# A change to a kernel

A Trainium2 kernel in raw Bass. Each change is traced through the code before it is run; then its result is given, and at the end why.

## The inputs

From the reference program:

~~~python
kernel_name = 'mk_conv_preact_d1_conv_nchw256_988218'
_drawn_inputs = setup_inputs
def setup_inputs(seed: int = 0):
    np.random.seed(seed)
    _w = jnp.asarray
    def _rec_inputs():
        import jax
        import jax.numpy as jnp
        _gk = jax.random.key(seed)
        x = -0.000125 + 0.9999 * jax.random.normal(jax.random.fold_in(_gk, 1), (8, 256, 128, 128), jnp.float32)
        return x
    x = _rec_inputs()
    def _L0_conv_setup():
        import jax, jax.numpy as jnp
        import numpy as np
        B, C, H, W = (8, 256, 128, 128)
        HEADS = 16
        HEADC = C // HEADS
        EPS = 1e-05
        def _layernorm(x, w, b):
            mean = jnp.mean(x, axis=-1, keepdims=True)
            std = jnp.std(x, axis=-1, keepdims=True, ddof=1)
            return (x - mean) / (std + EPS) * w + b
        key = jax.random.key(seed)
        k1, k2 = jax.random.split(key)
        x = jax.random.normal(k1, (B, C, H, W), dtype=jnp.float32)
        w_qkv = jax.random.normal(k2, (3 * C, C), dtype=jnp.float32) * (1.0 / np.sqrt(C))
        b_qkv = jnp.zeros((3 * C,), dtype=jnp.float32)
        kln_w = jnp.ones((HEADS, HEADC), dtype=jnp.float32)
        kln_b = jnp.zeros((HEADS, HEADC), dtype=jnp.float32)
        vln_w = jnp.ones((HEADS, HEADC), dtype=jnp.float32)
        vln_b = jnp.zeros((HEADS, HEADC), dtype=jnp.float32)
        return {'x': x, 'w_qkv': w_qkv, 'b_qkv': b_qkv, 'kln_w': kln_w, 'kln_b': kln_b, 'vln_w': vln_w, 'vln_b': vln_b}
    _L0_conv_all = _L0_conv_setup()
    _L0_conv_in = {k: v for k, v in _L0_conv_all.items() if k in ('w_qkv', 'b_qkv', 'kln_w', 'kln_b', 'vln_w', 'vln_b', )}
    del _L0_conv_all
    return {
        "x": x,
        "L0_conv_w_qkv": _L0_conv_in["w_qkv"],
        "L0_conv_b_qkv": _L0_conv_in["b_qkv"],
        "L0_conv_kln_w": _L0_conv_in["kln_w"],
        "L0_conv_kln_b": _L0_conv_in["kln_b"],
        "L0_conv_vln_w": _L0_conv_in["vln_w"],
        "L0_conv_vln_b": _L0_conv_in["vln_b"],
    }
def setup_inputs(seed=0):
    import zlib
    import numpy as np
    out = dict(_drawn_inputs(seed))
    spreads = {'L0_conv_b_qkv': (0.0, 0.1),
     'L0_conv_kln_w': (1.0, 0.2),
     'L0_conv_kln_b': (0.0, 0.1),
     'L0_conv_vln_w': (1.0, 0.2),
     'L0_conv_vln_b': (0.0, 0.1)}
    factors = {}
    for name, (base, spread) in spreads.items():
        noise = np.random.default_rng([zlib.crc32(name.encode()), seed]).standard_normal(out[name].shape)
        drawn = base * np.exp(spread * noise) if base else spread * noise
        out[name] = jnp.asarray(drawn.astype(out[name].dtype))
    for name, factor in factors.items():
        out[name] = (out[name] * factor).astype(out[name].dtype)
    return out
~~~

## The kernel

This version passes the check below. Parts that the changes do not touch are left out, as marked.

~~~python
from contextlib import ExitStack
import concourse.bass as bass
from concourse import mybir
B, C, H, W = 8, 256, 128, 128
N = H * W
HEADS, D = 16, 16
J = D - 1
P = 128
HALVES = C // P
NG = 32
GROUP = C // NG
# ... lines 12 to 36 stand in the diff
bf16 = mybir.dt.bfloat16
ALU = mybir.AluOpType
ACT = mybir.ActivationFunctionType
AX = mybir.AxisListType
RMAX = bass.bass_isa.ReduceOp.max
def build(nc, x, w_qkv, b_qkv, kln_w, kln_b, vln_w, vln_b, consts, out):
    x_v = x.rearrange("b (a p) h w -> b p a (h w)", p=P)
    out_v = out.rearrange("b (a p) h w -> b p a (h w)", p=P)
    ctx = ExitStack()
    with ctx:
        def sb(name, shape, dt):
# ... lines 48 to 59 stand in the diff
        w_hi = sb("w_hi", [P, HALVES, KV], fp16)
        w_lo = sb("w_lo", [P, HALVES, KV], fp16)
# ... lines 62 to 73 stand in the diff
        dev = sb("dev", [P, HALVES], fp32)
        dev2 = sb("dev2", [P, HALVES], fp32)
        gmean = sb("gmean", [P, HALVES], fp32)
        gvar = sb("gvar", [P, HALVES], fp32)
        std = sb("std", [P, HALVES], fp32)
# ... lines 79 to 90 stand in the diff
        klb = setup_room(PAIR, PAIRS)
        lk = setup_room(PAIR, PAIRS * 32).rearrange("p (t n) -> p t n", t=PAIRS)
        vlw = setup_room(P, C)
        vlb = setup_room(P, C)
        wmax = setup_room(P, HALVES * 32).rearrange("p (a n) -> p a n", a=HALVES)
# ... lines 96 to 108 stand in the diff
        setup_cleared = sem("setup_cleared")
        setup_w = sem("setup_w")
        setup_g = sem("setup_g")
        setup_lk = sem("setup_lk")
# ... lines 113 to 122 stand in the diff
        std_ready = sem("std_ready")
        normed = sem("normed")
        hi_ready = sem("hi_ready")
        split_ready = sem("split_ready")
        projected = sem("projected")
# ... lines 128 to 134 left out
        s_ready = sem("s_ready")
        u_prod = sem("u_prod")
# ... lines 137 to 154 stand in the diff
            body(B - 1, False)
        def blocks(eng, body):
            body(0, True, False)
            with eng.Fori(1, BLOCKS - 1) as k:
                body(k, False, False)
# ... lines 160 to 166 stand in the diff
                sp.dma_start(vlw, vln_w.rearrange("(one h) d -> one (h d)", one=1).to_broadcast([P, C])).then_inc(consts_in, 16)
                sp.dma_start(vlb, vln_b.rearrange("(one h) d -> one (h d)", one=1).to_broadcast([P, C])).then_inc(consts_in, 16)
                sp.wait_ge(setup_cleared, 1)
                for row in range(2):
# ... lines 171 to 225 stand in the diff
                nc.gpsimd.tensor_tensor(s16, sigma[:, j % 4, :, :],
                                        eps_h[:, None, :].to_broadcast([P, GT, 2 * HEADS]),
                                        ALU.add).then_inc(pool_sig, 1)
                pool.wait_ge(pool_sig, n + 1)
                nc.gpsimd.tensor_tensor(sig_kv[:, j % 4, :, :], kv[:, j % 4, :, 0:HEADS, J],
# ... lines 231 to 237 stand in the diff
                        sigmas(n0 + j, j)
# ... lines 239 to 266 stand in the diff
                def body(k, first, last):
                    n0 = (b * BLOCKS + k) * STEPS
                    for j in range(STEPS):
                        n = n0 + j
                        z = prod[:, 2 * (j % 2):2 * (j % 2) + 2, 0:KV]
                        act.wait_ge(projected, n + 1)
                        if not (first and j < 2):
                            act.wait_ge(summed, n - 1)
                        nc.scalar.activation(
                            scratch[:, j % 2, 0:GT * KV].rearrange("p (t n) -> p t n", t=GT), z,
                            ACT.Square).then_inc(squared, 1)
                        if not (first and j < 4):
                            act.wait_ge(kv_done, n - 3)
                        nc.scalar.activation(
# ... lines 281 to 287 stand in the diff
                            if q < QUARTERS:
                                highs(b, k, q, not first)
# ... lines 290 to 309 stand in the diff
            images(act, image)
        @block.vector
        def _(dve):
            count = [0, 0]
            def own(ins):
                count[1] += 1
                ins.then_inc(dve_step, 1)
# ... lines 317 to 334 stand in the diff
                own(dve.tensor_reduce(wmax[:, a, :], prod[:, a, 0:KV].rearrange("p (h j) -> p h j", j=J),
                                      AX.X, ALU.max, apply_absolute_value=True))
            own(dve.tensor_reduce(bmax, prod[0:3, 2, 0:KV].rearrange("p (h j) -> p h j", j=J),
                                  AX.X, ALU.max, apply_absolute_value=True))
# ... lines 339 to 349 stand in the diff
                                      alpha[:, :, None].to_broadcast([P, 2 * HEADS, J]), ALU.mult))
                own(dve.tensor_copy(w_hi[:, a, :], ws))
                own(dve.tensor_tensor(w_lo[:, a, :], ws, w_hi[:, a, :], ALU.subtract))
            own(dve.tensor_tensor(bs.rearrange("p (h j) -> p h j", j=J),
# ... lines 354 to 377 stand in the diff
                for a in range(HALVES):
                    ins = dve.bn_aggr(chan[:, a, :], stats[:, a, :, :])
                ins.then_inc(chan_ready, 1)
                dve.wait_ge(group_sum, 2 * b + 1)
                own(dve.tensor_copy(gmean[:, :], small[:, 0:HALVES]))
                own(dve.tensor_tensor(dev[:, :], chan[:, :, 0], gmean[:, :], ALU.subtract))
                own(dve.tensor_tensor(dev2[:, :], dev[:, :], dev[:, :], ALU.mult))
                dve.tensor_tensor(dev[:, :], dev2[:, :], chan[:, :, 1], ALU.add).then_inc(chan_ready, 1)
                dve.wait_ge(group_sum, 2 * b + 2)
                dve.tensor_scalar(gvar[:, :], small[:, 0:HALVES], GN_EPS, None, ALU.add).then_inc(var_ready, 1)
                dve.wait_ge(std_ready, b + 1)
                own(dve.reciprocal(rstd[:, :], std[:, :]))
# ... lines 390 to 405 stand in the diff
                dve.wait_ge(sig_kv_ready, n + 1)
                dve.reciprocal(kv[:, j % 4, :, HEADS:, J], kv[:, j % 4, :, 0:HEADS, J])
                dve.reciprocal(inv_kv[:, j % 4, :, :], sig_kv[:, j % 4, :, :]).then_inc(inv_ready, 1)
                dve.wait_ge(copied, n + 1)
                dve.wait_ge(inv_ready, n + 1)
                for t in range(GT):
# ... lines 412 to 420 stand in the diff
                count[0], count[1] = b * IMAGE_OWN + setup_steps, 0
                for q in range(3):
                    normalise(b, 0, q)
                def body(k, first, last):
                    n0 = (b * BLOCKS + k) * STEPS
                    for j in range(STEPS):
                        sum_squares(n0 + j, j)
                        if j == 0:
                            normalise(b, k, 3)
                        elif j % SPQ == 0 and not last:
                            normalise(b, k + 1, j // SPQ - 1)
# ... lines 432 to 466 stand in the diff
                    o = prod[:, a, 0:KV].rearrange("p (v x) -> p v x", v=2)[:, :, 30 * t:30 * t + 30]
                    pe.matmul(o, wt[:, t, a * P:(a + 1) * P], hel, start=True, stop=True)
                o = prod[0:3, 2, 0:KV].rearrange("p (v x) -> p v x", v=2)[:, :, 30 * t:30 * t + 30]
                ins = pe.matmul(o, b3[:, t, :], hel, start=True, stop=True)
            ins.then_inc(setup_w, 1)
            for t in range(PAIRS):
# ... lines 473 to 480 stand in the diff
                pe.wait_ge(chan_ready, 2 * b + 2)
                pe.matmul(small[:, 0:HALVES], avg, dev[:, :], start=True, stop=True).then_inc(group_sum, 1)
            def accumulate(n, j, start, stop):
                pe.wait_ge(v_scaled, n + 1)
                for t in range(GT):
                    for g in range(2):
                        ins = pe.matmul(acc[:, g, 0:P],
                                        kv[:, j % 4, t, 8 * g:8 * g + 8, :],
                                        kv[:, j % 4, t, HEADS + 8 * g:HEADS + 8 * g + 8, :],
                                        start=start and t == 0, stop=stop and t == GT - 1,
                                        skip_group_check=True)
                ins.then_inc(kv_done, 1)
            def project(n, j):
                for t in range(GT):
                    o = prod[:, 2 * (j % 2) + t, 0:KV]
                    pe.matmul(o, ones_rows[:, :], bias_rows[:, :], start=True, stop=False)
                    tok = (j % SPQ) * GT * TILE + t * TILE
                    for a in range(HALVES):
                        hi = y_hi[:, j // SPQ, a, tok:tok + TILE]
                        lo = y_lo[:, j // SPQ, a, tok:tok + TILE]
                        pe.matmul(o, hi, w_hi[:, a, :], start=False, stop=False)
                        pe.matmul(o, hi, w_lo[:, a, :], start=False, stop=False)
# ... lines 503 to 515 stand in the diff
                        if not (first and j < 2):
                            accumulate(n0 + j - 2, (j - 2) % STEPS, first and j == 2, False)
                    if last:
                        accumulate(n0 + STEPS - 2, STEPS - 2, False, False)
                        accumulate(n0 + STEPS - 1, STEPS - 1, False, True)
                blocks(pe, body)
                pe.wait_ge(s_ready, b + 1)
                pe.wait_ge(copied, ISTEPS * (b + 1))
                for g in range(2):
                    ins = pe.matmul(prod[:, g, 0:C + 1], s_mat[:, g, :], g_mat[:, g, :], start=True, stop=True)
                ins.then_inc(u_prod, 1)
                pe.wait_ge(u_ready, b + 1)
                for g in range(2):
                    for a in range(HALVES):
                        pe.matmul(prod[:, 2, a * C + g * P:a * C + (g + 1) * P],
                                  u_mat[:, g, a * P:(a + 1) * P], l_mat[:, g, :], start=True, stop=True)
                for g in range(2):
# ... lines 533 to 552 stand in the diff
            group_stats(0)
            images(pe, image)
def _tables():
# ... lines 556 to 560 left out
    t = np.zeros((P, C_WIDTH))
    for h in range(2):
        for kind in range(2):
            r = 48 * h + 16 * (1 + kind)
            t[r:r + D, C_HEL + 30 * kind + J * h:C_HEL + 30 * kind + J * (h + 1)] = q
        t[48 * h:48 * h + D, C_QG + 16 * h:C_QG + 16 * h + J] = q
        t[48 * h:48 * h + D, C_EG + 16 * h + J] = 1.0
    for h in range(8):
        s = slice(16 * h, 16 * h + 16)
        t[16 * h:16 * h + J, C_QL + 16 * h:C_QL + 16 * h + 16] = q.T
        t[16 * h + J, C_EL + 16 * h:C_EL + 16 * h + 16] = 1.0
        t[s, C_MASK + 16 * h:C_MASK + 16 * h + 16] = 1.0 / N
    for g in range(P // GROUP):
        t[GROUP * g:GROUP * (g + 1), C_AVG + GROUP * g:C_AVG + GROUP * (g + 1)] = 1.0 / GROUP
# ... lines 575 to 596 left out
~~~

## The check

Each version is built for the chip and then run in the instruction-level simulator with its race detector on. The run must end, and the outputs must be finite and agree with the reference within bounds. A version can fail by a data race, a semaphore race, a deadlock, NaN or inf, wrong values, a read of memory that it has not written, or a refusal by the build. The simulator fills memory that was never written with NaN and refuses most reads of bytes that still belong to an earlier tile.

## Change 1, to the kernel above

~~~diff
--- before.py
+++ after.py
@@ -12,25 +12,32 @@
 PAIR = 2 * 3 * D
 PAIRS = HEADS // 2
 GN_EPS, LN_EPS = 1e-5, 1e-5
+SLOT = 1024
+ISLOTS = N // SLOT
+SLOTS = ISLOTS + 3
 BLOCK = 2048
+PARTS = BLOCK // SLOT
 BLOCKS = N // BLOCK
-SLOTS = BLOCKS + 1
 QTOK = 512
 QUARTERS = BLOCK // QTOK
+QPP = QUARTERS // PARTS
+IQ = QUARTERS * BLOCKS
 TILE = 128
 GT = 2
 STEPS = BLOCK // (TILE * GT)
 SPQ = STEPS // QUARTERS
 ISTEPS = STEPS * BLOCKS
 KV = 2 * HEADS * J
-UNITS = 4
-UTOK = BLOCK // 2
-IMAGE_OWN = 6
+UNITS = 2 * PARTS
+IU = UNITS * BLOCKS
+IMAGE_OWN = 8
 GRANT = 2
 Y_SCALE = 64.0
 W_SCALE = 1024.0
-C_HEL, C_QG, C_EG = 0, 60, 92
-C_QL, C_EL, C_MASK, C_AVG, C_E3 = 124, 252, 380, 508, 636
+M_SCALE = 1024.0
+TINY = 1e-30
+C_MASK, C_AVG, C_KEPT = 0, 128, 256
+C_HEL, C_QG, C_EG, C_QL, C_EL, C_E3 = 256, 316, 348, 380, 508, 636
 C_WIDTH = 640
 fp32 = mybir.dt.float32
 fp16 = mybir.dt.float16
@@ -48,12 +55,11 @@
             return ctx.enter_context(nc.sbuf_tensor(name, shape, dt))
         def sem(name):
             return ctx.enter_context(nc.semaphore(name))
-        ring = sb("ring", [P, SLOTS, HALVES, BLOCK], fp32)
+        ring = sb("ring", [P, SLOTS, HALVES, SLOT], fp32)
         y_hi = sb("y_hi", [P, QUARTERS, HALVES, QTOK], fp16)
         y_lo = sb("y_lo", [P, QUARTERS, HALVES, QTOK], fp16)
         kv = sb("kv", [P, 4, GT, 2 * HEADS, D], fp32)
-        scratch = sb("scratch", [P, 2, UTOK], fp32)
-        ssq = sb("ssq", [P, 4, GT, 2 * HEADS], fp32)
+        scratch = sb("scratch", [P, 2, SLOT], fp32)
         sigma = sb("sigma", [P, 4, GT, 2 * HEADS], fp32)
         sig_kv = sb("sig_kv", [P, 4, GT, HEADS], fp32)
         inv_kv = sb("inv_kv", [P, 4, GT, HEADS], fp32)
@@ -62,12 +68,19 @@
         bias_rows = sb("bias_rows", [P, KV], bf16)
         ones_rows = sb("ones_rows", [P, P], bf16)
         eps_h = sb("eps_h", [P, 2 * HEADS], fp32)
-        tab = sb("tab", [P, C_WIDTH], fp32)
+        tab = sb("tab", [P, C_KEPT], fp32)
         g_mat = sb("g_mat", [P, 2, C + 1], fp32)
         l_mat = sb("l_mat", [P, 2, P], fp32)
-        s_mat = sb("s_mat", [P, 2, P], fp32)
-        u_mat = sb("u_mat", [P, 2, C + 1], fp32)
-        m_mat = sb("m_mat", [P, HALVES, C], fp32)
+        kv_flat = kv[:, :, :, :, :].rearrange("p i t h j -> p (i t h j)")
+        s_mat = kv_flat[:, 0:2 * P].rearrange("p (g n) -> p g n", g=2)
+        u_mat = kv_flat[:, 1024:1024 + 2 * (C + 1)].rearrange("p (g n) -> p g n", g=2)
+        m_hi = sb("m_hi", [P, HALVES, C], fp16)
+        m_lo = sb("m_lo", [P, HALVES, C], fp16)
+        gl_max = sb("gl_max", [P, 4], fp32)
+        gl_scale = sb("gl_scale", [P, 4], fp32)
+        gl_inv = sb("gl_inv", [P, 4], fp32)
+        row_scale = sb("row_scale", [P, 2], fp32)
+        out_scale = sb("out_scale", [P, 2], fp32)
         shift = sb("shift", [P, HALVES], fp32)
         stats = sb("stats", [P, HALVES, N // 512, 6], fp32)
         chan = sb("chan", [P, HALVES, 2], fp32)
@@ -79,12 +92,13 @@
         rstd = sb("rstd", [P, HALVES], fp32)
         y_scale = sb("y_scale", [P, HALVES], fp32)
         x_scale = sb("x_scale", [P, HALVES], fp32)
-        room = ring[:, SLOTS - 1, :, :].rearrange("p a n -> p (a n)")
+        room = ring[:, SLOTS - 2:SLOTS, :, :].rearrange("p s a n -> p (s a n)")
         at = [0]
         def setup_room(rows, width):
             at[0] += width
-            assert at[0] <= HALVES * BLOCK
+            assert at[0] <= 2 * HALVES * SLOT
             return room[0:rows, at[0] - width:at[0]]
+        tab2 = setup_room(P, C_WIDTH - C_KEPT)
         wt = setup_room(PAIR, PAIRS * (C + 1)).rearrange("p (t n) -> p t n", t=PAIRS)
         b3 = setup_room(PAIR, PAIRS * 3).rearrange("p (t n) -> p t n", t=PAIRS)
         klw = setup_room(PAIR, PAIRS)
@@ -96,13 +110,14 @@
         bmax = setup_room(3, 32)
         amax = setup_room(P, 32)
         alpha = setup_room(P, 32)
-        ws = room[:, 0:KV]
-        bs = room[0:3, KV:2 * KV]
-        bpart = room[0:3, 2 * KV:3 * KV]
+        w0 = C_WIDTH - C_KEPT
+        ws = room[:, w0:w0 + KV]
+        bs = room[0:3, w0 + KV:w0 + 2 * KV]
+        bpart = room[0:3, w0 + 2 * KV:w0 + 3 * KV]
         prod = ctx.enter_context(nc.psum_tensor("prod", [P, 4, 512], fp32))
         acc = ctx.enter_context(nc.psum_tensor("acc", [P, 2, 512], fp32))
         small = ctx.enter_context(nc.psum_tensor("small", [P, 512], fp32))
-        hel = tab[0:PAIR, C_HEL:C_HEL + 60].rearrange("p (v x) -> p v x", v=2)
+        hel = tab2[0:PAIR, C_HEL - C_KEPT:C_HEL - C_KEPT + 60].rearrange("p (v x) -> p v x", v=2)
         avg = tab[:, C_AVG:C_AVG + P]
         mask = tab[:, C_MASK:C_MASK + P]
         consts_in = sem("consts_in")
@@ -113,10 +128,12 @@
         setup_amax = sem("setup_amax")
         setup_wmax = sem("setup_wmax")
         setup_b3 = sem("setup_b3")
+        setup_rows = sem("setup_rows")
+        setup_scale = sem("setup_scale")
         setup_done = sem("setup_done")
-        first_in = [sem(f"first_in{i}") for i in range(BLOCKS)]
-        refill_in = sem("refill_in")
-        stored = sem("stored")
+        first_in = [sem(f"first_in{i}") for i in range(ISLOTS)]
+        refill_in = [sem("refill_in_even"), sem("refill_in_odd")]
+        stored = [sem("stored_even"), sem("stored_odd")]
         chan_ready = sem("chan_ready")
         group_sum = sem("group_sum")
         var_ready = sem("var_ready")
@@ -137,18 +154,25 @@
         u_ready = sem("u_ready")
         m_prod = sem("m_prod")
         m_ready = sem("m_ready")
+        shift_ready = sem("shift_ready")
         mixed = sem("mixed")
-        evacuated = sem("evacuated")
+        shifted = sem("shifted")
         added = sem("added")
         pool_sig = sem("pool_sig")
         act_setup = sem("act_setup")
         inv_ready = sem("inv_ready")
         stats_done = sem("stats_done")
+        carried = {e.engine: sem(f"carried_{n}") for n, e in (("sp", nc.sync), ("act", nc.scalar), ("pool", nc.gpsimd))}
         dve_step = sem("dve_step")
         block = ctx.enter_context(nc.Block())
-        def y_block(g):
-            return ring[:, bass.ds(g % SLOTS, 1), :, :] if not isinstance(g, int) else \
-                ring[:, g % SLOTS:g % SLOTS + 1, :, :]
+        def slot(i):
+            return ring[:, i % SLOTS:i % SLOTS + 1, :, :] if isinstance(i, int) else \
+                ring[:, bass.ds(i % SLOTS, 1), :, :]
+        def quarter(b, k, q):
+            tok = (q % QPP) * QTOK
+            return slot((b * BLOCKS + k) * PARTS + q // QPP)[:, :, :, tok:tok + QTOK]
+        def settled(eng):
+            eng.sem_inc(carried[eng.engine], 1)
         def images(eng, body):
             with eng.Fori(0, B - 1) as b:
                 body(b, True)
@@ -160,7 +184,8 @@
             body(BLOCKS - 1, False, True)
         @block.sync
         def _(sp):
-            sp.dma_start(tab[:, :], consts).then_inc(consts_in, 16)
+            sp.dma_start(tab[:, :], consts[:, 0:C_KEPT]).then_inc(consts_in, 16)
+            sp.dma_start(tab2, consts[:, C_KEPT:]).then_inc(consts_in, 16)
             with nc.allow_non_contiguous_dma(reason="small parameters"):
                 sp.dma_start(wt[:, :, 0:C], w_qkv.rearrange("(t p) c -> p t c", p=PAIR)).then_inc(consts_in, 16)
                 sp.dma_start(wt[:, :, C:C + 1], b_qkv.rearrange("(t p one) -> p t one", p=PAIR, one=1)).then_inc(consts_in, 16)
@@ -171,55 +196,54 @@
                     q0 = row * 3 * D
                     sp.dma_start(klw[q0:q0 + D, :], kln_w.rearrange("(t r) d -> r d t", r=2)[row]).then_inc(consts_in, 16)
                     sp.dma_start(klb[q0:q0 + D, :], kln_b.rearrange("(t r) d -> r d t", r=2)[row]).then_inc(consts_in, 16)
-            for g in range(BLOCKS):
-                if g >= 3:
-                    sp.wait_ge(first_in[g - 3], 16)
-                sp.dma_start(ring[:, g, :, :], x_v[0, :, :, g * BLOCK:(g + 1) * BLOCK]).then_inc(first_in[g], 16)
+            for i in range(ISLOTS):
+                if i >= 4:
+                    sp.wait_ge(first_in[i - 4], 16)
+                sp.dma_start(ring[:, i, :, :], x_v[0, :, :, i * SLOT:(i + 1) * SLOT]).then_inc(first_in[i], 16)
+            sp.dma_start(ring[:, ISLOTS, :, :], x_v[1, :, :, 0:SLOT]).then_inc(refill_in[0], 16)
             sp.wait_ge(setup_done, 1)
-            sp.dma_start(ring[:, SLOTS - 1, :, :], x_v[1, :, :, 0:BLOCK]).then_inc(refill_in, 16)
-            def store(b, k, g):
-                o = sp.snap(b * (C * N) + k * BLOCK)
-                slot = sp.snap((g % SLOTS) * (HALVES * BLOCK))
-                sp.wait_ge(added, GRANT + UNITS * (g + 1))
-                sp.dma_start(block_at(out, o), slot_at(slot)).then_inc(stored, 16)
-            def refill(b, k, g):
-                o = sp.snap(b * (C * N) + k * BLOCK)
-                slot = sp.snap((g % SLOTS) * (HALVES * BLOCK))
-                sp.wait_ge(stored, 16 * (g + 1))
-                sp.wait_ge(refill_in, 16 * (g + 1))
-                sp.dma_start(slot_at(slot), block_at(x, o)).then_inc(refill_in, 16)
+            sp.dma_start(ring[:, ISLOTS + 1, :, :], x_v[1, :, :, SLOT:2 * SLOT]).then_inc(refill_in[1], 16)
             ring_flat = ring[:, :, :, :].rearrange("p s a n -> p (s a n)")
-            def slot_at(slot):
-                return ring_flat[:, bass.ds(slot, HALVES * BLOCK)].rearrange("p (a n) -> p a n", a=HALVES)
-            def block_at(t, o):
-                return bass.AP(tensor=t.tensor, offset=o, ap=[[N, P], [P * N, HALVES], [1, BLOCK]])
-            with sp.Fori(0, B - 2) as b:
-                with sp.Fori(0, BLOCKS - 1) as k:
-                    store(b, k, b * BLOCKS + k)
-                    refill(b + 1, k + 1, b * BLOCKS + k)
-                store(b, BLOCKS - 1, b * BLOCKS + BLOCKS - 1)
-                refill(b + 2, 0, b * BLOCKS + BLOCKS - 1)
-            b = B - 2
-            with sp.Fori(0, BLOCKS - 1) as k:
-                store(b, k, b * BLOCKS + k)
-                refill(b + 1, k + 1, b * BLOCKS + k)
-            store(b, BLOCKS - 1, b * BLOCKS + BLOCKS - 1)
-            b = B - 1
-            with sp.Fori(0, BLOCKS) as k:
-                store(b, k, b * BLOCKS + k)
-            sp.wait_ge(stored, 16 * B * BLOCKS)
+            def slot_at(i):
+                return ring_flat[:, bass.ds((i % SLOTS) * (HALVES * SLOT), HALVES * SLOT)]\
+                    .rearrange("p (a n) -> p a n", a=HALVES)
+            def tokens_at(t, pair, odd):
+                o = (pair // (ISLOTS // 2)) * (C * N) + (pair % (ISLOTS // 2)) * (2 * SLOT) + odd * SLOT
+                return bass.AP(tensor=t.tensor, offset=o, ap=[[N, P], [P * N, HALVES], [1, SLOT]])
+            def store(i, odd):
+                sp.wait_ge(added, GRANT + 4 * i + 2 * odd + 2)
+                settled(sp)
+                sp.dma_start(tokens_at(out, i, odd), slot_at(2 * i + odd)).then_inc(stored[odd], 16)
+            def refill(i, odd):
+                sp.wait_ge(stored[1 - odd], 16 * (i - ISLOTS // 2))
+                sp.wait_ge(refill_in[odd], 16 * (i - ISLOTS // 2))
+                settled(sp)
+                sp.dma_start(slot_at(2 * i + odd), tokens_at(x, i, odd)).then_inc(refill_in[odd], 16)
+            with sp.Fori(0, (B - 1) * ISLOTS // 2 - 1) as i:
+                store(i, 0)
+                refill(i + ISLOTS // 2 + 1, 0)
+                store(i, 1)
+                refill(i + ISLOTS // 2 + 1, 1)
+            with sp.Fori((B - 1) * ISLOTS // 2 - 1, B * ISLOTS // 2) as i:
+                store(i, 0)
+                sp.wait_ge(stored[1], 16 * (i + 1))
+                settled(sp)
+                store(i, 1)
+                sp.wait_ge(stored[0], 16 * (i + 1))
+                settled(sp)
+            sp.wait_ge(stored[0], 16 * (B * ISLOTS // 2))
+            sp.wait_ge(stored[1], 16 * (B * ISLOTS // 2 + 1))
         @block.gpsimd
         def _(pool):
             nc.gpsimd.memset(klw, 0.0)
             nc.gpsimd.memset(klb, 0.0).then_inc(setup_cleared, 1)
             pool.wait_ge(setup_wmax, 1)
             nc.gpsimd.partition_all_reduce(amax, wmax[:, 0, :], P, RMAX).then_inc(setup_amax, 1)
-            def lows(b, k, q):
-                g = b * BLOCKS + k
-                pool.wait_ge(hi_ready, QUARTERS * g + q + 1)
-                nc.gpsimd.tensor_tensor(
-                    y_lo[:, q:q + 1, :, :], y_block(g)[:, :, :, q * QTOK:(q + 1) * QTOK],
-                    y_hi[:, q:q + 1, :, :], ALU.subtract).then_inc(split_ready, 1)
+            def lows(phase, b, k, q):
+                pool.wait_ge(hi_ready, IQ * (2 * b + phase) + QUARTERS * k + q + 1)
+                settled(pool)
+                nc.gpsimd.tensor_tensor(y_lo[:, q:q + 1, :, :], quarter(b, k, q),
+                                        y_hi[:, q:q + 1, :, :], ALU.subtract).then_inc(split_ready, 1)
             def sigmas(n, j):
                 pool.wait_ge(sigma_ready, n + 1)
                 s16 = kv[:, j % 4, :, :, J]
@@ -231,7 +255,7 @@
                                         kv[:, j % 4, :, HEADS:, J], ALU.mult).then_inc(sig_kv_ready, 1)
             def image(b, more):
                 for q in range(2):
-                    lows(b, 0, q)
+                    lows(0, b, 0, q)
                 def body(k, first, last):
                     n0 = (b * BLOCKS + k) * STEPS
                     for j in range(STEPS):
@@ -239,28 +263,42 @@
                         if j % SPQ == SPQ - 1:
                             q = j // SPQ + 2
                             if q < QUARTERS:
-                                lows(b, k, q)
+                                lows(0, b, k, q)
                             elif not last:
-                                lows(b, k + 1, q - QUARTERS)
+                                lows(0, b, k + 1, q - QUARTERS)
                 blocks(pool, body)
+                for q in range(QPP):
+                    lows(1, b, 0, q)
+                with pool.Fori(0, BLOCKS - 1) as k:
+                    for q in range(QUARTERS):
+                        if q + QPP < QUARTERS:
+                            lows(1, b, k, q + QPP)
+                        else:
+                            lows(1, b, k + 1, q + QPP - QUARTERS)
+                for q in range(QPP, QUARTERS):
+                    lows(1, b, BLOCKS - 1, q)
             images(pool, image)
         @block.scalar
         def _(act):
             act.wait_ge(setup_g, 1)
             nc.scalar.activation(g_mat[:, 0, :], acc[:, 0, 0:C + 1], ACT.Copy).then_inc(act_setup, 1)
             nc.scalar.activation(g_mat[:, 1, :], acc[:, 1, 0:C + 1], ACT.Copy).then_inc(act_setup, 1)
-            act.wait_ge(act_setup, 2)
-            nc.scalar.activation(shift[:, :], tab[:, 0:HALVES], ACT.Copy).then_inc(evacuated, GRANT)
             def group_std(b):
                 act.wait_ge(var_ready, b + 1)
                 nc.scalar.activation(std[:, :], gvar[:, :], ACT.Sqrt).then_inc(std_ready, 1)
             def highs(b, k, q, waits):
-                g = b * BLOCKS + k
-                act.wait_ge(normed, QUARTERS * g + q + 1)
+                act.wait_ge(normed, IQ * b + QUARTERS * k + q + 1)
                 if waits:
-                    act.wait_ge(projected, SPQ * (QUARTERS * g + q - QUARTERS + 1))
-                nc.scalar.activation(y_hi[:, q:q + 1, :, :], y_block(g)[:, :, :, q * QTOK:(q + 1) * QTOK],
-                                     ACT.Copy).then_inc(hi_ready, 1)
+                    act.wait_ge(projected, SPQ * (IQ * b + QUARTERS * k + q - QUARTERS + 1))
+                settled(act)
+                nc.scalar.activation(y_hi[:, q:q + 1, :, :], quarter(b, k, q), ACT.Copy).then_inc(hi_ready, 1)
+            def highs_again(b, k, q, first):
+                if first:
+                    act.wait_ge(projected, SPQ * (IQ * b + IQ - QUARTERS + q + 1))
+                else:
+                    act.wait_ge(mixed, IU * b + UNITS * k - UNITS + 2 * (q // QPP) + 2)
+                settled(act)
+                nc.scalar.activation(y_hi[:, q:q + 1, :, :], quarter(b, k, q), ACT.Copy).then_inc(hi_ready, 1)
             def image(b, more):
                 for q in range(2):
                     highs(b, 0, q, False)
@@ -281,7 +319,7 @@
                             kv[:, j % 4, :, :, 0:J],
                             z.rearrange("p t (h j) -> p t h j", j=J), ACT.Copy).then_inc(copied, 1)
                         act.wait_ge(summed, n + 1)
-                        nc.scalar.activation(sigma[:, j % 4, :, :], ssq[:, j % 4, :, :], ACT.Sqrt,
+                        nc.scalar.activation(sigma[:, j % 4, :, :], sigma[:, j % 4, :, :], ACT.Sqrt,
                                              scale=1.0 / (D - 1)).then_inc(sigma_ready, 1)
                         if j % SPQ == SPQ - 1:
                             q = j // SPQ + 2
@@ -290,20 +328,28 @@
                             elif not last:
                                 highs(b, k + 1, q - QUARTERS, True)
                 blocks(act, body)
+                for q in range(QPP):
+                    highs_again(b, 0, q, True)
                 act.wait_ge(u_prod, b + 1)
-                nc.scalar.activation(u_mat[:, :, :], prod[:, 0:2, 0:C + 1], ACT.Copy).then_inc(u_ready, 1)
-                act.wait_ge(m_ready, b + 1)
-                with act.Fori(0, BLOCKS) as k:
-                    g = b * BLOCKS + k
+                nc.scalar.activation(u_mat, prod[:, 0:2, 0:C + 1], ACT.Copy).then_inc(u_ready, 1)
+                def body_b(k, first, last):
                     for u in range(UNITS):
-                        n = UNITS * g + u
-                        half = u % 2
-                        act.wait_ge(mixed, n + 1)
+                        n = IU * b + UNITS * k + u
+                        part, half = u // 2, u % 2
+                        if first and u == 0:
+                            act.wait_ge(shift_ready, b + 1)
                         act.wait_ge(added, n + 1)
+                        settled(act)
                         nc.scalar.activation(
-                            scratch[:, u % 2, :].rearrange("p (t n) -> p t n", t=2),
-                            prod[:, 2 * (u % 2):2 * (u % 2) + 2, :], ACT.Identity,
-                            bias=shift[:, half:half + 1]).then_inc(evacuated, 1)
+                            scratch[:, half:half + 1, :], slot((b * BLOCKS + k) * PARTS + part)[:, :, half, :],
+                            ACT.Identity, scale=x_scale[:, half:half + 1],
+                            bias=shift[:, half:half + 1]).then_inc(shifted, 1)
+                        q = QPP * part + QPP + half
+                        if q < QUARTERS:
+                            highs_again(b, k, q, first)
+                        elif not last:
+                            highs_again(b, k + 1, q - QUARTERS, False)
+                blocks(act, body_b)
                 if more:
                     group_std(b + 1)
             group_std(0)
@@ -317,18 +363,18 @@
                 dve.wait_ge(dve_step, count[0] + count[1])
             dve.memset(bias_rows[:, :], 0.0)
             dve.memset(ones_rows[:, :], 1.0)
-            dve.wait_ge(consts_in, 16 * 9)
+            dve.wait_ge(consts_in, 16 * 10)
             own(dve.tensor_copy(b3, wt[:, :, C:C + 1].to_broadcast([PAIR, PAIRS, 3])))
-            qg = tab[0:PAIR, C_QG:C_QG + 32]
-            eg = tab[0:PAIR, C_EG:C_EG + 32]
+            qg = tab2[0:PAIR, C_QG - C_KEPT:C_QG - C_KEPT + 32]
+            eg = tab2[0:PAIR, C_EG - C_KEPT:C_EG - C_KEPT + 32]
             for t in range(PAIRS):
                 own(dve.tensor_scalar(lk[:, t, :], qg, klw[:, t:t + 1], None, ALU.mult))
             for t in range(PAIRS):
                 ins = dve.scalar_tensor_tensor(lk[:, t, :], eg, klb[:, t:t + 1], lk[:, t, :], ALU.mult, ALU.add)
             ins.then_inc(setup_lk, 1)
             for g in range(2):
-                own(dve.tensor_tensor(l_mat[:, g, :], tab[:, C_QL:C_QL + P], vlw[:, g * P:(g + 1) * P], ALU.mult))
-                own(dve.tensor_tensor(vlb[:, g * P:(g + 1) * P], tab[:, C_EL:C_EL + P], vlb[:, g * P:(g + 1) * P], ALU.mult))
+                own(dve.tensor_tensor(l_mat[:, g, :], tab2[:, C_QL - C_KEPT:C_QL - C_KEPT + P], vlw[:, g * P:(g + 1) * P], ALU.mult))
+                own(dve.tensor_tensor(vlb[:, g * P:(g + 1) * P], tab2[:, C_EL - C_KEPT:C_EL - C_KEPT + P], vlb[:, g * P:(g + 1) * P], ALU.mult))
                 own(dve.tensor_tensor(l_mat[:, g, :], l_mat[:, g, :], vlb[:, g * P:(g + 1) * P], ALU.add))
             dve.wait_ge(setup_w, 1)
             for a in range(HALVES):
@@ -339,11 +385,21 @@
             own(dve.tensor_tensor(wmax[:, 0, :], wmax[:, 0, :], wmax[:, 1, :], ALU.max))
             dve.tensor_tensor(wmax[0:3, 0, :], wmax[0:3, 0, :], bmax, ALU.max).then_inc(setup_wmax, 1)
             dve.wait_ge(setup_amax, 1)
-            own(dve.tensor_scalar(amax, amax, 1e-30, None, ALU.max))
+            own(dve.tensor_scalar(amax, amax, TINY, None, ALU.max))
             own(dve.reciprocal(alpha, amax))
             own(dve.tensor_scalar(eps_h[:, :], alpha, LN_EPS * W_SCALE * Y_SCALE, None, ALU.mult))
             own(dve.tensor_scalar(alpha, alpha, W_SCALE, None, ALU.mult))
-            dve.wait_ge(setup_g, 1)
+            dve.wait_ge(act_setup, 2)
+            own(dve.tensor_reduce(gl_max[:, 0:2], g_mat[:, :, 0:C], AX.X, ALU.max, apply_absolute_value=True))
+            dve.tensor_reduce(gl_max[:, 2:4], l_mat[:, :, :], AX.X, ALU.max, apply_absolute_value=True).then_inc(setup_rows, 1)
+            dve.wait_ge(setup_scale, 1)
+            own(dve.tensor_scalar(gl_scale[:, :], small[:, 0:4], float(N), TINY, ALU.mult, ALU.max))
+            own(dve.reciprocal(gl_inv[:, :], gl_scale[:, :]))
+            for g in range(2):
+                own(dve.tensor_scalar(g_mat[:, g, :], g_mat[:, g, :], gl_inv[:, g:g + 1], None, ALU.mult))
+                own(dve.tensor_scalar(l_mat[:, g, :], l_mat[:, g, :], gl_inv[:, 2 + g:3 + g], None, ALU.mult))
+            own(dve.tensor_tensor(row_scale[:, :], gl_scale[:, 0:2], gl_scale[:, 2:4], ALU.mult))
+            own(dve.tensor_scalar(out_scale[:, :], row_scale[:, :], 1.0 / (M_SCALE * Y_SCALE), None, ALU.mult))
             for a in range(HALVES):
                 own(dve.tensor_tensor(ws.rearrange("p (h j) -> p h j", j=J),
                                       prod[:, a, 0:KV].rearrange("p (h j) -> p h j", j=J),
@@ -354,24 +410,24 @@
                                   prod[0:3, 2, 0:KV].rearrange("p (h j) -> p h j", j=J),
                                   alpha[0:3, :, None].to_broadcast([3, 2 * HEADS, J]), ALU.mult))
             own(dve.tensor_scalar(bs, bs, Y_SCALE, None, ALU.mult))
-            below = tab[0:3, C_E3:C_E3 + 3]
+            below = tab2[0:3, C_E3 - C_KEPT:C_E3 - C_KEPT + 3]
             for i in range(3):
                 own(dve.tensor_copy(bias_rows[0:3, :], bs))
                 if i < 2:
                     own(dve.tensor_scalar(bpart, bias_rows[0:3, :], below[:, i:i + 1], None, ALU.mult))
                     own(dve.tensor_tensor(bs, bs, bpart, ALU.subtract))
             dve.tensor_copy(gmean[:, :], tab[:, 0:HALVES]).then_inc(added, GRANT)
+            dve.tensor_copy(dev[:, :], tab[:, 0:HALVES]).then_inc(stored[1], 16)
             dve.tensor_copy(gvar[:, :], tab[:, 0:HALVES]).then_inc(setup_done, 1)
-            def block_stats(g, k, parts):
-                src = y_block(g)
-                for p in parts:
-                    a, s = p % 2, p // 2
-                    if isinstance(k, int):
-                        o = stats[:, a, k * 4 + s, :]
-                    else:
-                        o = stats[:, a, bass.ds(k * 4 + s, 1), :]
-                    dve.bn_stats(o, src[:, 0, a, s * 512:(s + 1) * 512] if isinstance(g, int)
-                                 else src[:, :, a, s * 512:(s + 1) * 512]).then_inc(stats_done, 1)
+            def slot_stats(i, k, part, pieces):
+                for p in pieces:
+                    a, h = p % 2, p // 2
+                    at = part * (SLOT // 512) + h
+                    o = stats[:, a, k * (BLOCK // 512) + at, :] if isinstance(k, int) else \
+                        stats[:, a, bass.ds(k * (BLOCK // 512) + at, 1), :]
+                    v = slot(i)[:, 0, a, h * 512:(h + 1) * 512] if isinstance(i, int) else \
+                        slot(i)[:, :, a, h * 512:(h + 1) * 512]
+                    dve.bn_stats(o, v).then_inc(stats_done, 1)
             def finish_stats(b):
                 dve.wait_ge(stats_done, 64 * (b + 1))
                 dve.memset(dev[:, :], 0.0)
@@ -390,16 +446,14 @@
                 own(dve.tensor_scalar(y_scale[:, :], rstd[:, :], Y_SCALE, None, ALU.mult))
                 own(dve.tensor_scalar(x_scale[:, :], std[:, :], 1.0 / Y_SCALE, None, ALU.mult))
             def normalise(b, k, q):
-                g = b * BLOCKS + k
-                src = y_block(g)
                 for a in range(HALVES):
-                    v = src[:, :, a, q * QTOK:(q + 1) * QTOK]
+                    v = quarter(b, k, q)[:, :, a, :]
                     ins = dve.tensor_scalar(v, v, gmean[:, a:a + 1], y_scale[:, a:a + 1],
                                             ALU.subtract, ALU.mult)
                 ins.then_inc(normed, 1)
             def sum_squares(n, j):
                 dve.wait_ge(squared, n + 1)
-                dve.tensor_reduce(ssq[:, j % 4, :, :],
+                dve.tensor_reduce(sigma[:, j % 4, :, :],
                                   scratch[:, j % 2, 0:GT * KV].rearrange("p (t h j) -> p t h j", t=GT, j=J),
                                   AX.X, ALU.add).then_inc(summed, 1)
             def scale_v(n, j):
@@ -412,9 +466,9 @@
                     v = kv[:, j % 4, t, HEADS:, 0:J]
                     ins = dve.tensor_tensor(v, v, inv_kv[:, j % 4, t, :, None].to_broadcast([P, HEADS, J]), ALU.mult)
                 ins.then_inc(v_scaled, 1)
-            for k in range(BLOCKS):
-                dve.wait_ge(first_in[k], 16)
-                block_stats(k, k, range(8))
+            for i in range(ISLOTS):
+                dve.wait_ge(first_in[i], 16)
+                slot_stats(i, i // PARTS, i % PARTS, range(4))
             finish_stats(0)
             setup_steps = count[1]
             def image(b, more):
@@ -432,35 +486,38 @@
                         scale_v(n0 + j, j)
                 blocks(dve, body)
                 dve.wait_ge(kv_done, ISTEPS * (b + 1))
-                dve.tensor_tensor(s_mat[:, :, :], acc[:, :, 0:P],
+                dve.tensor_tensor(s_mat, acc[:, :, 0:P],
                                   mask[:, None, :].to_broadcast([P, 2, P]), ALU.mult).then_inc(s_ready, 1)
                 dve.wait_ge(m_prod, b + 1)
-                dve.tensor_tensor(shift[:, :], small[:, 8:8 + HALVES], gmean[:, :], ALU.add)
-                dve.tensor_scalar(m_mat[:, :, :], prod[:, 2, :].rearrange("p (a c) -> p a c", a=HALVES),
-                                  1.0 / Y_SCALE, None, ALU.mult).then_inc(m_ready, 1)
+                m_psum = prod[:, 2, :].rearrange("p (a c) -> p a c", a=HALVES)
+                own(dve.tensor_scalar(m_hi[:, :, :], m_psum, M_SCALE, None, ALU.mult))
+                dve.scalar_tensor_tensor(m_lo[:, :, :], m_psum, M_SCALE, m_hi[:, :, :], ALU.mult, ALU.subtract)\
+                   .then_inc(m_ready, 1)
+                own(dve.tensor_tensor(shift[:, :], small[:, 8:8 + HALVES], row_scale[:, :], ALU.mult))
+                dve.tensor_tensor(shift[:, :], shift[:, :], gmean[:, :], ALU.add).then_inc(shift_ready, 1)
                 with dve.Fori(0, BLOCKS) as k:
-                    g = b * BLOCKS + k
-                    src = y_block(g)
                     for u in range(UNITS):
-                        n = UNITS * g + u
-                        half, part = u % 2, u // 2
-                        dve.wait_ge(evacuated, GRANT + n + 1)
-                        if half == 0:
-                            dve.wait_ge(mixed, n + 2)
-                        v = src[:, :, half, part * UTOK:(part + 1) * UTOK]
-                        dve.scalar_tensor_tensor(v, v, x_scale[:, half:half + 1],
-                                                 scratch[:, u % 2, :][:, None, :], ALU.mult, ALU.add).then_inc(added, 1)
+                        n = IU * b + UNITS * k + u
+                        part, half = u // 2, u % 2
+                        i = (b * BLOCKS + k) * PARTS + part
+                        dve.wait_ge(shifted, n + 1)
+                        dve.wait_ge(mixed, n + 1)
+                        dve.scalar_tensor_tensor(
+                            slot(i)[:, :, half, :].rearrange("p s (t n) -> p (s t) n", t=2),
+                            prod[:, 2 * half:2 * half + 2, :], out_scale[:, half:half + 1],
+                            scratch[:, half, :].rearrange("p (t n) -> p t n", t=2),
+                            ALU.mult, ALU.add).then_inc(added, 1)
                         if more:
-                            if u == 0:
-                                dve.wait_ge(refill_in, 16 * (g + 1))
-                            block_stats(g + BLOCKS, k, range(2 * u, 2 * u + 2))
+                            if half == 0:
+                                dve.wait_ge(refill_in[part], 16 * (b * BLOCKS + k + 1))
+                            slot_stats(i + ISLOTS, k, part, range(2 * half, 2 * half + 2))
                 if more:
                     finish_stats(b + 1)
                     assert count[1] == IMAGE_OWN
             images(dve, image)
         @block.tensor
         def _(pe):
-            pe.wait_ge(consts_in, 16 * 9)
+            pe.wait_ge(consts_in, 16 * 10)
             pe.wait_ge(setup_lk, 1)
             for t in range(PAIRS):
                 for a in range(HALVES):
@@ -473,8 +530,9 @@
                 r = 32 * (t % 4)
                 ins = pe.matmul(acc[r:r + 32, t // 4, 0:C + 1], lk[:, t, :], wt[:, t, :], start=True, stop=True)
             ins.then_inc(setup_g, 1)
+            pe.wait_ge(setup_rows, 1)
+            pe.matmul(small[:, 0:4], mask, gl_max[:, :], start=True, stop=True).then_inc(setup_scale, 1)
             pe.wait_ge(setup_done, 1)
-            pe.wait_ge(evacuated, GRANT)
             def group_stats(b):
                 pe.wait_ge(chan_ready, 2 * b + 1)
                 pe.matmul(small[:, 0:HALVES], avg, chan[:, :, 0], start=True, stop=True).then_inc(group_sum, 1)
@@ -503,13 +561,12 @@
                         ins = pe.matmul(o, lo, w_hi[:, a, :], start=False, stop=a == HALVES - 1)
                 ins.then_inc(projected, 1)
             def image(b, more):
-                pe.wait_ge(evacuated, GRANT + UNITS * BLOCKS * b)
+                pe.wait_ge(added, GRANT + IU * b)
                 def body(k, first, last):
-                    g = b * BLOCKS + k
-                    n0 = g * STEPS
+                    n0 = (b * BLOCKS + k) * STEPS
                     for j in range(STEPS):
                         if j % SPQ == 0:
-                            pe.wait_ge(split_ready, QUARTERS * g + j // SPQ + 1)
+                            pe.wait_ge(split_ready, 2 * IQ * b + QUARTERS * k + j // SPQ + 1)
                         if not (first and j < 2):
                             pe.wait_ge(copied, n0 + j - 1)
                         project(n0 + j, j)
@@ -533,20 +590,21 @@
                     ins = pe.matmul(small[:, 8 + g:9 + g], l_mat[:, g, :], u_mat[:, g, C:C + 1], start=True, stop=True)
                 ins.then_inc(m_prod, 1)
                 with pe.Fori(0, BLOCKS) as k:
-                    g = b * BLOCKS + k
-                    src = y_block(g)
                     pe.wait_ge(m_ready, b + 1)
                     for u in range(UNITS):
-                        n = UNITS * g + u
-                        half, part = u % 2, u // 2
-                        pe.wait_ge(evacuated, n + 1)
-                        for p in range(2):
-                            tok = part * UTOK + p * 512
+                        part, half = u // 2, u % 2
+                        if half == 0:
+                            pe.wait_ge(split_ready, IQ * (2 * b + 1) + QUARTERS * k + QPP * part + QPP)
+                        pe.wait_ge(added, IU * b + UNITS * k + u + 1)
+                        cols = slice(half * P, (half + 1) * P)
+                        for p in range(QPP):
+                            q = QPP * part + p
+                            o = prod[:, 2 * half + p, :]
                             for a in range(HALVES):
-                                ins = pe.matmul(prod[:, 2 * (u % 2) + p, :],
-                                                m_mat[:, a, half * P:(half + 1) * P],
-                                                src[:, :, a, tok:tok + 512].rearrange("p s n -> p (s n)"),
-                                                start=a == 0, stop=a == HALVES - 1)
+                                pe.matmul(o, m_hi[:, a, cols], y_hi[:, q, a, :], start=a == 0, stop=False)
+                                pe.matmul(o, m_hi[:, a, cols], y_lo[:, q, a, :], start=False, stop=False)
+                                ins = pe.matmul(o, m_lo[:, a, cols], y_hi[:, q, a, :], start=False,
+                                                stop=a == HALVES - 1)
                         ins.then_inc(mixed, 1)
                 if more:
                     group_stats(b + 1)
~~~

### Trace

1. Hunks in order.
- Constants: SLOT=1024, ISLOTS=16, SLOTS=19, PARTS=2, QPP=2, IQ=32, UNITS=4, IU=32, IMAGE_OWN=8, and new table columns.
- Buffers: `ring` becomes 19 slots. `ssq`, `m_mat` and the separate `s_mat`/`u_mat` go, the last two becoming views of `kv`. `m_hi`, `m_lo` and `gl_*` are new.
- `room` covers slots 17 and 18, with `tab2` in it.
- Semaphores: `refill_in` and `stored` are split by parity; `shift_ready`, `shifted`, `setup_rows`, `setup_scale` and `carried` are new; `evacuated` goes.
- SP: two loops over slot pairs, the second for the last stores. Pool: a second phase of `lows`. ACT: `highs_again` and a shift of the slot into `scratch`.
- DVE: row scaling, hi/lo split of M, final add from PSUM. PE: fp16 mixing.

2. Does SBUF fit? ring 19·2·1024·4 = 155648; y_hi+y_lo 16384; kv 16384; scratch 8192: 196608. sigma, sig_kv, inv_kv add 2048: 198656. w_hi, w_lo 3840: 202496. bias, ones, eps 1344: 203840. tab 1024, g_mat 2056, l_mat 1024: 207944. m_hi, m_lo 2048: 209992. stats 1536: 211528. Small tensors 152: 211680. The Trainium skill's SBUF page gives about 208 KiB usable, 212992. That leaves 1312 bytes, enough for modest padding of some fifteen small tensors.

3. Does the setup room fit, and what overlays what? 384+2056+24+8+8+256+256+256+64+32+32+32 = 3408 ≤ 4096. `ws` is 384..864, `bs` to 1344, `bpart` to 1824, all over `wt` (384..2440). PE's last `wt` read increments `setup_g`; ACT waits on it, and DVE waits `act_setup` 2 before `ws` is written. `tab2` (0..384) survives for `below`. The parameter DMAs number 6+4 = 10, and both waits say `16 * 10`. Table columns 256..639 minus 256 lie inside 384.

4. Row scaling. DVE reduces `g_mat` after `act_setup` 2 and `l_mat` after own waits, then raises `setup_rows`. PE writes `small[:, 0:4]`, and DVE reads it after `setup_scale`. The mask holds 1/N on 16×16 blocks, so times N gives one sum of row maxima per head. The scale is uniform in a head, so output row p is restored by `row_scale[p, g]`. The normalised M is bounded by roughly max|S|, about 15, and times 1024 fits fp16.

5. Ring refill. Slots 0..15 and 16 load before `setup_done`; 17 after it. At i=0, `refill(9,0)` writes slot 18 and waits `stored[1]` ≥ 16. Who supplies that? The DVE copy `.then_inc(stored[1], 16)`, before `setup_done`. Trip i: slot 2i+18 is ring place 2i−1, and the wait 16(i+1) on `stored[1]` counts the grant plus stores 0..i−1, so store (i−1,1) has landed. Slot 2i+19 is place 2i, waiting `stored[0]` ≥ 16(i+1), which is store (i,0). Last refill is i=54: pair 63, slots 126 and 127 of 128. The tail waits 16·64 and 16·65, both reached.

6. Can two DMAs on one semaphore overlap? `store(i+1,0)` follows the wait in `refill(i+9,1)`; `store(i+1,1)` follows that in `refill(i+10,0)`. The tail waits alternate likewise, and each refill waits for its predecessor of the same parity. No. One oddity remains: the skill's DMA page asks for a semaphore that is 0 at first DMA use, and `stored[1]` is 16. The absolute waits count that 16 and no other increment can meet the first wait, so order holds; a checker objection is a residual risk.

7. `store` waits 2+4i+2·odd+2. Slot 2i+odd ends with unit 4i+2·odd+1, which raises `added` to exactly that. Stats wait `refill_in[part]` ≥ 16(8b+k+1): pair 8(b+1)+k is the (8b+k+1)-th load of its parity. 16 slots × 4 pieces = 64 for `stats_done`.

8. `kv` aliases. `s_mat` is kv[0] floats 0..255; `u_mat` is 1024..1537, in kv[1]. DVE writes `s_mat` after `kv_done` 64(b+1), when every accumulate has read. ACT writes `u_mat` after `u_prod`. The next image's first kv write has no `kv_done` wait; is it ordered? ACT waits `projected` n+1, and PE matmuls complete in program order after the reads of both views. Pool follows through `sigma_ready`.

9. `sigma` in place: DVE writes, ACT takes the root after `summed`, Pool reads. DVE rewrites at n+4, after `scale_v(n)` waited `sig_kv_ready`, itself behind Pool's read. Closed.

10. Phase B high halves. ACT makes quarters 0,1; unit 0 makes 2, unit 1 makes 3, units 2 and 3 the next block's 0 and 1: 32 in order. Pool takes (0;0,1), then (k;2,3),(k+1;0,1), then (7;2,3), matching `hi_ready`. Reuse: block 0 waits projected 2(32b+29+q), the last block's quarter. Block k waits mixed 32b+4k−4+2·part+2, the previous block's two units of that part. The next image's unwaited highs sit behind `normed`, which DVE issues after all its `mixed` waits.

11. Unit n, bank by bank. PE waits added ≥ n+1; with the grant of 2, unit n−2 is finished, so banks 2·half and 2·half+1 are free. For the first units, ACT has evacuated banks 0,1 (`u_ready`), DVE bank 2 (`m_ready`), and bank 3 is covered by `copied`. ACT's `scratch[half]` uses the same count. DVE overwrites the slot after `shifted` and `mixed`; PE had waited split_ready for both quarters of the part, so Pool's and ACT's slot reads are over. PE's next image waits added ≥ 2+32b.

12. Is there a cycle? Block k, u=2: ACT needs unit 4k added, which needs mixed 4k+1, needing only quarters 0,1 made in block k−1. PE at unit 4k+2 needs quarters 2,3, issued by ACT after units 0 and 1. Nothing closes.

13. Own counts: six in `finish_stats` plus m_hi and the first shift make 8. `shift` and `x_scale` are rewritten only after the previous image's last `shifted`. `shift_ready` guards ACT's first unit.

14. Operands. M and y are both fp16 pairs; each output is 512 fp32 in one bank, with start on the first matmul only. The final add has one PSUM and one SBUF tensor, both [P,2,512]. Its output merges a size-1 slot dimension, stride-independent. PSUM is only read by DVE there. The algebra gives x−mean plus gmean and the bias term, plus M·y rescaled by `row_scale`/(1024·64).

15. Weighing. No fault follows from the printed lines. Riskiest is the slot overwrite in phase B, closed by `dve.wait_ge(mixed, n + 1)` behind PE's `split_ready` wait. Remaining doubts are the DVE grant on a DMA semaphore, the tight SBUF fit, and `//` on loop values in `tokens_at`, whose lowering is unseen. The forecast is a pass.

Verdict before the run: it passes the check (chance of passing: 80 in 100).

### Result

The version passed the check.

## Why change 1 passed

A near version was refused by the build:

~~~text
AssertionError: ran out of SBUF while allocating tensor stats (dt.float32[128, 2, 32, 6]); need 1536B, have 88B (base=229256, top=229344)
  line 639, in kernel: build(nc, *args)
  line 86, in build: stats = sb("stats", [P, HALVES, N // 512, 6], fp32)
  line 55, in sb: return ctx.enter_context(nc.sbuf_tensor(name, shape, dt))
~~~

From that version to this one (the hunks that bear on the fault; 9 others are left out):

~~~diff
--- before.py
+++ after.py
@@ -37,6 +37,6 @@
 M_SCALE = 1024.0
 TINY = 1e-30
-C_HEL, C_QG, C_EG = 0, 60, 92
-C_QL, C_EL, C_MASK, C_AVG, C_E3 = 124, 252, 380, 508, 636
+C_MASK, C_AVG, C_KEPT = 0, 128, 256
+C_HEL, C_QG, C_EG, C_QL, C_EL, C_E3 = 256, 316, 348, 380, 508, 636
 C_WIDTH = 640
 fp32 = mybir.dt.float32
@@ -61,5 +61,4 @@
         kv = sb("kv", [P, 4, GT, 2 * HEADS, D], fp32)
         scratch = sb("scratch", [P, 2, SLOT], fp32)
-        ssq = sb("ssq", [P, 4, GT, 2 * HEADS], fp32)
         sigma = sb("sigma", [P, 4, GT, 2 * HEADS], fp32)
         sig_kv = sb("sig_kv", [P, 4, GT, HEADS], fp32)
@@ -70,5 +69,5 @@
         ones_rows = sb("ones_rows", [P, P], bf16)
         eps_h = sb("eps_h", [P, 2 * HEADS], fp32)
-        tab = sb("tab", [P, C_WIDTH], fp32)
+        tab = sb("tab", [P, C_KEPT], fp32)
         g_mat = sb("g_mat", [P, 2, C + 1], fp32)
         l_mat = sb("l_mat", [P, 2, P], fp32)
@@ -100,4 +99,5 @@
             assert at[0] <= 2 * HALVES * SLOT
             return room[0:rows, at[0] - width:at[0]]
+        tab2 = setup_room(P, C_WIDTH - C_KEPT)
         wt = setup_room(PAIR, PAIRS * (C + 1)).rearrange("p (t n) -> p t n", t=PAIRS)
         b3 = setup_room(PAIR, PAIRS * 3).rearrange("p (t n) -> p t n", t=PAIRS)
@@ -111,11 +111,12 @@
         amax = setup_room(P, 32)
         alpha = setup_room(P, 32)
-        ws = room[:, 0:KV]
-        bs = room[0:3, KV:2 * KV]
-        bpart = room[0:3, 2 * KV:3 * KV]
+        w0 = C_WIDTH - C_KEPT
+        ws = room[:, w0:w0 + KV]
+        bs = room[0:3, w0 + KV:w0 + 2 * KV]
+        bpart = room[0:3, w0 + 2 * KV:w0 + 3 * KV]
         prod = ctx.enter_context(nc.psum_tensor("prod", [P, 4, 512], fp32))
         acc = ctx.enter_context(nc.psum_tensor("acc", [P, 2, 512], fp32))
         small = ctx.enter_context(nc.psum_tensor("small", [P, 512], fp32))
-        hel = tab[0:PAIR, C_HEL:C_HEL + 60].rearrange("p (v x) -> p v x", v=2)
+        hel = tab2[0:PAIR, C_HEL - C_KEPT:C_HEL - C_KEPT + 60].rearrange("p (v x) -> p v x", v=2)
         avg = tab[:, C_AVG:C_AVG + P]
         mask = tab[:, C_MASK:C_MASK + P]
@@ -181,5 +185,6 @@
         @block.sync
         def _(sp):
-            sp.dma_start(tab[:, :], consts).then_inc(consts_in, 16)
+            sp.dma_start(tab[:, :], consts[:, 0:C_KEPT]).then_inc(consts_in, 16)
+            sp.dma_start(tab2, consts[:, C_KEPT:]).then_inc(consts_in, 16)
             with nc.allow_non_contiguous_dma(reason="small parameters"):
                 sp.dma_start(wt[:, :, 0:C], w_qkv.rearrange("(t p) c -> p t c", p=PAIR)).then_inc(consts_in, 16)
@@ -281,4 +291,5 @@
                 if waits:
                     act.wait_ge(projected, SPQ * (IQ * b + QUARTERS * k + q - QUARTERS + 1))
+                settled(act)
                 nc.scalar.activation(y_hi[:, q:q + 1, :, :], quarter(b, k, q), ACT.Copy).then_inc(hi_ready, 1)
             def highs_again(b, k, q, first):
@@ -308,5 +320,5 @@
                             z.rearrange("p t (h j) -> p t h j", j=J), ACT.Copy).then_inc(copied, 1)
                         act.wait_ge(summed, n + 1)
-                        nc.scalar.activation(sigma[:, j % 4, :, :], ssq[:, j % 4, :, :], ACT.Sqrt,
+                        nc.scalar.activation(sigma[:, j % 4, :, :], sigma[:, j % 4, :, :], ACT.Sqrt,
                                              scale=1.0 / (D - 1)).then_inc(sigma_ready, 1)
                         if j % SPQ == SPQ - 1:
@@ -351,8 +364,8 @@
             dve.memset(bias_rows[:, :], 0.0)
             dve.memset(ones_rows[:, :], 1.0)
-            dve.wait_ge(consts_in, 16 * 9)
+            dve.wait_ge(consts_in, 16 * 10)
             own(dve.tensor_copy(b3, wt[:, :, C:C + 1].to_broadcast([PAIR, PAIRS, 3])))
-            qg = tab[0:PAIR, C_QG:C_QG + 32]
-            eg = tab[0:PAIR, C_EG:C_EG + 32]
+            qg = tab2[0:PAIR, C_QG - C_KEPT:C_QG - C_KEPT + 32]
+            eg = tab2[0:PAIR, C_EG - C_KEPT:C_EG - C_KEPT + 32]
             for t in range(PAIRS):
                 own(dve.tensor_scalar(lk[:, t, :], qg, klw[:, t:t + 1], None, ALU.mult))
@@ -361,6 +374,6 @@
             ins.then_inc(setup_lk, 1)
             for g in range(2):
-                own(dve.tensor_tensor(l_mat[:, g, :], tab[:, C_QL:C_QL + P], vlw[:, g * P:(g + 1) * P], ALU.mult))
-                own(dve.tensor_tensor(vlb[:, g * P:(g + 1) * P], tab[:, C_EL:C_EL + P], vlb[:, g * P:(g + 1) * P], ALU.mult))
+                own(dve.tensor_tensor(l_mat[:, g, :], tab2[:, C_QL - C_KEPT:C_QL - C_KEPT + P], vlw[:, g * P:(g + 1) * P], ALU.mult))
+                own(dve.tensor_tensor(vlb[:, g * P:(g + 1) * P], tab2[:, C_EL - C_KEPT:C_EL - C_KEPT + P], vlb[:, g * P:(g + 1) * P], ALU.mult))
                 own(dve.tensor_tensor(l_mat[:, g, :], l_mat[:, g, :], vlb[:, g * P:(g + 1) * P], ALU.add))
             dve.wait_ge(setup_w, 1)
@@ -441,5 +454,5 @@
             def sum_squares(n, j):
                 dve.wait_ge(squared, n + 1)
-                dve.tensor_reduce(ssq[:, j % 4, :, :],
+                dve.tensor_reduce(sigma[:, j % 4, :, :],
                                   scratch[:, j % 2, 0:GT * KV].rearrange("p (t h j) -> p t h j", t=GT, j=J),
                                   AX.X, ALU.add).then_inc(summed, 1)
~~~

The easiest break was SBUF space. The message gives the rule: `stats` needs 1536 B, and the near version had 88 B between base=229256 and top=229344, so it was 1448 B short. Two declarations recover the room. `tab = sb("tab", [P, C_KEPT], fp32)` drops 384 columns, 1536 B, and removing `ssq` drops 4·2·32·4 = 1024 B. With 2560 B less, the base before `stats` is 226696 by the message's figures. After `stats` it is 228232, leaving 1112 B for nine small tensors of 80 B before padding.

Both savings reuse memory, so their order matters. `tab2` lies in ring slot 17, floats 0..383 of `room`. `w0 = C_WIDTH - C_KEPT` keeps `ws`, `bs` and `bpart` off it, and the load of slot 17 follows `sp.wait_ge(setup_done, 1)`, after the last read through `below`. `sigma` now holds the sums as well. ACT roots it in place after `act.wait_ge(summed, n + 1)`. DVE rewrites that buffer four steps later, after `scale_v` waited on `sig_kv_ready`, which follows Pool's reads.

The near version's refusal shows only the space fault. It also lacks `settled`, whose effect no printed run isolates.

The trace in hindsight. The forecast was right. Step 2 decided it, and steps 3 and 9 closed the two reuses that made the room. Step 2's 1312 B is raw: the near version's tensors before `stats` sum to 212624 B, so its base of 229256 holds 16632 B more, 248 B beyond a 16 KiB reserve, and the top is 32 B under 224 KiB. The fit still holds. The pass settles step 15's doubts for this check: the DVE grant on `stored[1]`, the space, and `//` on loop values. It does not settle the skill's rule that a DMA semaphore be 0 at first DMA use; on a chip that is not run. Step 4's bound of about 15 was estimated. The trace never traced `settled`. `finish_stats` is printed whole, partly in the kernel and partly as lines of the diff, and its six `own` calls bear out step 13's count.

To carry over. When a change wins SBUF by moving constants into a setup overlay and merging two step buffers, add up every tensor in bytes against the allocator's limit, then find the wait that places each overlay's last read before the next write to those bytes.
